# A change to a kernel

A Trainium2 kernel in raw Bass. Each change is traced through the code before it is run; then its result is given, and at the end why.

## The inputs

The reference program's inputs, by name, type and shape:

~~~text
x: float32 [32, 56, 256]
ctx_2048: float32 [32, 1500, 256]
mask_BxS2_ik0: int32 [32, 1500]
g_xattn: float32 [1]
g_ffn: float32 [1]
L0_xattn_Wq: float32 [256, 256]
L0_xattn_bq: float32 [256]
L0_xattn_Wk: float32 [256, 256]
L0_xattn_bk: float32 [256]
L0_xattn_Wv: float32 [256, 256]
L0_xattn_bv: float32 [256]
L0_xattn_Wo: float32 [256, 256]
L0_xattn_bo: float32 [256]
L0_xattn_ln_gamma: float32 [256]
L0_xattn_ln_beta: float32 [256]
L0_xattn_residual_scale: float32 []
L0_ffn_w_router: float32 [256, 8]
L0_ffn_w_fc: float32 [8, 256, 256]
L0_ffn_w_proj: float32 [8, 256, 256]
~~~

## The kernel

This version passes the check below. Parts that the changes do not touch are left out, as marked.

~~~python
import concourse.bass as bass
from concourse import mybir
from contextlib import ExitStack
B, S, D, T = 32, 56, 256, 1500
NH, HD = 16, 16
P = 128
KD = D // P
TC = 125
GC = 4
TG = TC * GC
NG = T // TG
NC = NG * GC
TOK = B * S
NT = TOK // P
NP = B // 2
PW = 2 * S
PG = 2 * NG
PC = 2 * NC
RT = 12
ST = 4
HS = NH // ST
HW = HS * HD
NE = 8
FT = 256
NF = TOK // FT
VW = HD + 1
PB = 6
# ... lines 28 to 34 stand in the diff
BIG = 3.0e38
# ... lines 36 to 42 stand in the diff
    AX = mybir.AxisListType
    with ExitStack() as ctx:
        def sem(name):
            return ctx.enter_context(nc.semaphore(name))
        def sb(name, shape, dt=fp32, scope=ctx):
            return scope.enter_context(nc.sbuf_tensor(name, shape, dt))
        def plain(ap):
            return ap.bitcast(fp32)
        def wait(eng, s, value):
            if not isinstance(value, int) or value > 0:
                eng.wait_ge(s, value)
        def step(f, e):
            return f * NE + e if isinstance(f, int) else None
        yT_hi = sb("yT_hi", [P, KD, TOK], fp32r)
        yT_lo = sb("yT_lo", [P, KD, TOK], fp32r)
        we_hi = sb("we_hi", [P, NW, KD, D], fp32r)
        we_lo = sb("we_lo", [P, NW, KD, D], fp32r)
        w_raw = sb("w_raw", [P, KD, D])
        wo = sb("wo", [P, KD, D])
# ... lines 62 to 68 stand in the diff
        tg = sb("tg", [P, 2])
        rs = sb("rs", [P, 1])
        held = [sb(f"held_{i}", [P, 1]) for i in range(3)]
        xq = sb("xq", [P, D])
        xn = sb("xn", [P, D])
        xr = sb("xr", [P, D])
# ... lines 75 to 84 stand in the diff
        var_e = [sb(f"var_e_{i}", [P, 1]) for i in range(3)]
        rstd = [sb(f"rstd_{i}", [P, 1]) for i in range(3)]
        att = ExitStack()
        wk_hi = sb("wk_hi", [P, KD, D], fp32r, scope=att)
# ... lines 89 to 129 left out
        ffn.close()
        sc_ps = ctx.enter_context(nc.psum_tensor("sc_ps", [P, 4, 512], fp32))
# ... lines 132 to 140 stand in the diff
        mask_in = sem("mask_in")
        wk_in = sem("wk_in")
# ... lines 143 to 161 left out
        k_lo = sem("k_lo")
        v_evac = sem("v_evac")
        q_step = sem("q_step")
        q_ready = sem("q_ready")
        scores_done = sem("scores_done")
        exp_done = sem("exp_done")
# ... lines 168 to 175 stand in the diff
        xT_done = sem("xT_done")
        qp_done = sem("qp_done")
# ... lines 178 to 185 stand in the diff
        op_done = sem("op_done")
        dlt_evac = sem("dlt_evac")
# ... lines 188 to 191 left out
        yt_done = sem("yt_done")
        yhi_done = sem("yhi_done")
        ylo_done = sem("ylo_done")
# ... lines 195 to 203 left out
        acc_in = [sem(f"acc_in{i}") for i in range(3)]
# ... lines 205 to 217 left out
        def _(sp):
            sp.dma_start(raw[:, 0, :, :], a["ctxT"][0]).then_inc(raw_in[0], 16)
            sp.dma_start(cst[:, :], a["cst"]).then_inc(cst_in, 16)
            sp.dma_start(wv[:, :, :], a["wv"]).then_inc(wv_in, 16)
            sp.dma_start(mask_i[0:TC, :], a["mask"]).then_inc(mask_in, 16)
            sp.dma_start(raw[:, 1, :, :], a["ctxT"][1]).then_inc(raw_in[1], 16)
            sp.dma_start(wr[:, :, :], a["wr"]).then_inc(wr_split, 16)
            sp.dma_start(wo[:, :, :], a["wo"]).then_inc(wo_in, 16)
# ... lines 226 to 247 stand in the diff
                    .then_inc(acc_in[part], 16)
                if part == 0:
                    pack(NP - 1)
            for f in range(NF):
                sp.wait_ge(acc_done, 2 * NE * (f + 1))
                sp.dma_start(out[:, 2 * f:2 * f + 2, :], acc[:, 2 * f:2 * f + 2, :]).then_inc(out_done, 16)
            sp.wait_ge(out_done, 16 * NF)
        @block.gpsimd
        def _(pool):
# ... lines 257 to 259 left out
            def inv_std(ln, i):
                pool.wait_ge(var_done[ln], i + 1)
                pool.tensor_tensor(rstd[ln][0:PW, :], var_e[ln][0:PW, :], mhalf[0:PW, :], ALU.pow)\
                    .then_inc(rstd_done[ln], 1)
            def x_plus_beta(i):
                pool.wait_ge(xr_in, 16 * i + 16)
                pool.tensor_tensor(xr[0:PW, :], xr[0:PW, :], bet[0:PW, :], ALU.add).then_inc(xb_done, 1)
            def expert_lo(i):
# ... lines 268 to 277 stand in the diff
                    inv_std(2, i - 1)
# ... lines 279 to 287 stand in the diff
                    at = step(f, e)
# ... lines 289 to 301 stand in the diff
            def mm3(ps, w_h, w_l, m_h, m_l, first, last):
                pe.matmul(ps, w_h, m_h, start=first, stop=False)
                pe.matmul(ps, w_h, m_l, start=False, stop=False)
                return pe.matmul(ps, w_l, m_h, start=False, stop=last)
            def k_proj(n, m, s, side=None):
# ... lines 307 to 312 left out
                for k in range(KD):
                    last = mm3(k_ps[:, m, 0:TG], wk_hi[:, k, ws], wk_lo[:, k, ws], c_hi[:, s, k, :], c_lo[:, s, k, :],
                               k == 0, k == KD - 1)
                last.then_inc(kproj_done, 1)
            def v_proj(n, half, s):
# ... lines 318 to 320 left out
                for j in range(2):
                    cs = slice((2 * half + j) * TC, (2 * half + j + 1) * TC)
                    for k in range(KD):
                        last = mm3(v_bank[0:TC, j * D:(j + 1) * D], c_hi[:, s, k, cs], c_lo[:, s, k, cs],
                                   wv_hi[:, k, :], wv_lo[:, k, :], k == 0, k == KD - 1)
                last.then_inc(vproj_done, 1)
# ... lines 327 to 337 stand in the diff
                else:
                    pe.wait_ge(kpart_done, 2 * (n - 1) + half + 1)
                    pe.wait_ge(vpart_done, 2 * (n - 1) + half + 1)
                k_rows = slice(part * HW, (part + 1) * HW)
# ... lines 342 to 362 left out
            def scores(i, c):
# ... lines 364 to 371 left out
                for m in range(KD):
                    for term, (k, q) in enumerate(((kh, q_hi), (kh, q_lo), (kl, q_hi))):
                        for r in range(2):
                            rows = slice(r * HW, (r + 1) * HW)
                            last = pe.matmul(sc_ps[0:TC, 2 * (c % 2) + r, m * HS * S:(m + 1) * HS * S],
                                             k[rows, g % 2, m, cs], q[rows, b, m, :, :], start=term == 0, stop=term == 2)
                last.then_inc(scores_done, 1)
            def pv(i, c):
# ... lines 380 to 385 left out
                for h in range(NH):
                    col, q = divmod(h, ST)
                    at = (h // HS % 2 * KD + h // (2 * HS)) * HS + h % HS
                    last = pe.matmul(o_ps[q * 32:q * 32 + VW, col * S:(col + 1) * S], vst[0:TC, c // GC % 2, c % GC, h, :],
# ... lines 390 to 420 stand in the diff
                both = logit_ps[part][:, t * 2 * NE:(t + 1) * 2 * NE]
                pe.matmul(both, yT_hi[:, 0, ts], wr_2[:, 0, :, :], start=True, stop=False, skip_group_check=True)
                for k in range(KD):
# ... lines 424 to 435 stand in the diff
                    more = not (final and q == PG - 1)
                    if first and q == 1:
                        pe.wait_ge(o_clear, 1)
# ... lines 439 to 446 stand in the diff
                    if first and q == 0:
                        pe.wait_ge(v_evac, 2)
                    scores(i, c + 1)
                    if not more:
                        pe.wait_ge(ylo_done, NP - 1)
                        pe.wait_ge(wr_split, 18)
                        pe.wait_ge(k_lo, KD * B * NG)
                        for t in range(RT):
# ... lines 455 to 475 stand in the diff
            x_transpose(0, first_side)
            pe.wait_ge(wq_in, 16)
            q_proj(0, first_side)
            pe.wait_ge(wlo_done, 1)
            k_proj(0, 0, 0)
            k_proj(0, 1, 0)
# ... lines 482 to 493 stand in the diff
                for m in range(KD):
                    ws = slice(m * P, (m + 1) * P)
                    for k in range(KD):
                        last = mm3(sc_ps[:, e % 2, m * FT:(m + 1) * FT], we_hi[:, 2 * e, k, ws], we_lo[:, 2 * e, k, ws],
                                   yT_hi[:, k, bass.ds(f * FT, FT)], yT_lo[:, k, bass.ds(f * FT, FT)], k == 0, k == KD - 1)
                last.then_inc(fc_done, 1)
            def proj(f, e):
# ... lines 501 to 503 left out
                for t in range(2):
                    ts = slice(t * P, (t + 1) * P)
                    for k in range(KD):
                        last = mm3(sc_ps[:, 2 + e % 2, t * D:(t + 1) * D], h_hi[:, e % NB, k, ts], h_lo[:, e % NB, k, ts],
                                   we_hi[:, 2 * e + 1, k, :], we_lo[:, 2 * e + 1, k, :], k == 0, k == KD - 1)
                last.then_inc(y2_done, 1)
            def experts(f, first=False):
                for e in range(NE):
# ... lines 512 to 529 stand in the diff
            pe.wait_ge(welo_done, NW)
            pe.wait_ge(exp_done, B * NC - 1)
            fc(0, 0)
            for d in range(GC, 0, -1):
# ... lines 534 to 540 stand in the diff
        @block.scalar
        def _(act):
# ... lines 543 to 547 left out
            def ctx_high(n, s, count):
# ... lines 549 to 551 left out
                act.activation(c_hi[:, s, :, :], raw[:, s, :, :], ACT.Copy).then_inc(ctx_hi, 1)
            def exps(i, c):
                n = i * PC + c
                act.wait_ge(scores_done, n + 1)
                wait(act, pv_done, n - PB + 1)
# ... lines 557 to 575 stand in the diff
                act.dma_start(w_raw[:, :, :], a["we"][bass.ds(i, 1)].squeeze(0)).then_inc(wraw_in, 16)
            def expert_hi(i):
                act.wait_ge(wraw_in, 16 * i + 16)
                act.activation(we_hi[:, bass.ds(i, 1), :, :].squeeze(1), w_raw[:, :, :], ACT.Copy).then_inc(wehi_done, 1)
            def load_xq(i):
                wait(act, xn_done, i)
                act.dma_start(xq[0:PW, :], a["x"][bass.ds(i * PW, PW), :]).then_inc(xq_in, 16)
            def load_xr(i):
                wait(act, x1_done, i)
                act.dma_start(xr[0:PW, :], a["x"][bass.ds(i * PW, PW), :]).then_inc(xr_in, 16)
            def store_x1(i):
                act.wait_ge(x1_done, i + 1)
                act.dma_start(x1_dram[bass.ds(i * PW, PW), :], x1[0:PW, :]).then_inc(x1_out, 16)
            def second_of_two(part):
# ... lines 590 to 600 stand in the diff
                        load_xr(i)
                        if not final:
# ... lines 603 to 615 stand in the diff
                        k_hi_evac(i * PG + q + 1, half, (q + 1) % 2)
                    if half == 0:
                        exps(i, 2 * u + 1)
                    if u == 1:
                        expert_hi(i)
                    if u == 11 and final:
                        second_of_two(0)
# ... lines 623 to 636 left out
            for m in range(KD):
# ... lines 638 to 646 stand in the diff
                    at = step(f, e)
                    act.wait_ge(fc_done, u + 1)
                    if not (first and e < 2):
                        act.wait_ge(sq_done, u - 1)
                    act.activation(h_relu[:, e % 2, :, :], sc_ps[:, e % 2, :].rearrange("p (m n) -> p m n", m=KD),
                                   ACT.Relu).then_inc(relu_done, 1)
                    act.wait_ge(sq_done, u + 1)
# ... lines 654 to 670 stand in the diff
        def _(dve):
# ... lines 672 to 676 left out
            def statistics(ln, i, src):
                dve.bn_stats(st6[ln][0:PW, :], src[0:PW, :]).then_inc(ln_step[ln], 1)
                dve.wait_ge(ln_step[ln], 2 * i + 1)
                dve.memset(held[ln][:, :], 0.0)
                dve.bn_aggr(mv[ln][0:PW, :], st6[ln][0:PW, :]).then_inc(ln_step[ln], 1)
                dve.wait_ge(ln_step[ln], 2 * i + 2)
# ... lines 683 to 688 stand in the diff
                dve.wait_ge(k_hi, KD * n + m + 1)
                dve.scalar_tensor_tensor(kl[:, s, m, :], k_ps[:, m, 0:TG], bk[:, m:m + 1], plain(kh[:, s, m, :]),
                                         ALU.add, ALU.subtract).then_inc(k_lo, 1)
# ... lines 692 to 695 left out
            def v_evac_step(n, half, s):
                v_bank = first_v[half] if isinstance(n, int) and n == 0 else v_ps
                dve.wait_ge(vproj_done, 2 * n + half + 1)
                wait(dve, pv_done, (n - 2) * GC + 2 * half + 2)
                shape = [TC, 2, NH, HD]
                dve.tensor_tensor(vst[0:TC, s, 2 * half:2 * half + 2, :, 0:HD],
# ... lines 702 to 708 stand in the diff
                                  bq[:, :].unsqueeze(2).to_broadcast([P, KD, PW]), ALU.add).then_inc(qT_done, 1)
            def q_split(i, b):
                n = 2 * i + b
                src = qT[:, :, b * S:(b + 1) * S]
                dve.wait_ge(qT_done, i + 1)
                wait(dve, q_ready, 2 * n)
                dve.tensor_copy(q_rnd[:, :, :], src).then_inc(q_step, 1)
                dve.wait_ge(q_step, 2 * n + 1)
                dve.tensor_tensor(q_rem[:, :, :], src, plain(q_rnd[:, :, :]), ALU.subtract).then_inc(q_step, 1)
            def q_high(i, b):
                n = 2 * i + b
                dve.wait_ge(q_step, 2 * n + 2)
                wait(dve, scores_done, NC * (n - 1))
                q_diagonal(q_hi, b, plain(q_rnd[:, :, :]))
            def q_low(i, b):
                dve.wait_ge(q_step, 2 * (2 * i + b) + 2)
                q_diagonal(q_lo, b, q_rem[:, :, :])
            def q_diagonal(dst, b, part):
                shape = [P, KD, HS, S]
                dve.tensor_tensor(dst[:, b, :, :, :], part.unsqueeze(2).to_broadcast(shape),
                                  hmask[:, :].unsqueeze(1).unsqueeze(3).to_broadcast(shape), ALU.mult).then_inc(q_ready, 1)
            def o_evac_step(i, b):
                dve.wait_ge(pv_done, NC * (2 * i + b + 1))
                if b == 0:
# ... lines 733 to 755 stand in the diff
                statistics(1, i, dlt)
            def x_after(i):
                normalised(1, i, dlt, dlt).then_inc(x1_step, 1)
                dve.wait_ge(x1_step, 2 * i + 1)
                dve.tensor_tensor(dlt[0:PW, :], dlt[0:PW, :], gam[0:PW, :], ALU.mult).then_inc(x1_step, 1)
                dve.wait_ge(x1_step, 2 * i + 2)
                dve.wait_ge(xb_done, i + 1)
                wait(dve, x1_out, 16 * i)
                dve.tensor_tensor(x1[0:PW, :], dlt[0:PW, :], xr[0:PW, :], ALU.add).then_inc(x1_done, 1)
            def x_after_statistics(i):
                dve.wait_ge(x1_done, i + 1)
# ... lines 767 to 773 stand in the diff
                shape = [P, t1 - t0, NE]
                revs = rev_e[:, :].unsqueeze(1).to_broadcast(shape)
                return t0, t1, revs, (lambda b: b[:, t0:t1].unsqueeze(2).to_broadcast(shape))
            def route_largest(part, top, pick):
# ... lines 778 to 804 left out
            def clip(i, c):
# ... lines 806 to 873 stand in the diff
            dve.wait_ge(xq_in, 16)
            statistics(0, 0, xq)
            normalised(0, 0, xn, xq).then_inc(xn_done, 1)
# ... lines 877 to 883 left out
            q_split(0, 0)
            q_high(0, 0)
            q_low(0, 0)
            dve.wait_ge(mask_in, 16)
# ... lines 888 to 894 stand in the diff
                v_evac_step(0, half, 0)
            dve.memset(o_ps[:, :], 0.0).then_inc(o_clear, 1)
            dve.memset(held[0][:, :], 0.0).then_inc(ylo_done, 1)
# ... lines 898 to 906 left out
            dve.wait_ge(wr_split, 17)
# ... lines 908 to 916 stand in the diff
                for t in range(2):
# ... lines 918 to 923 left out
            def experts(f, first=False):
                for e in range(NE):
                    u = f * NE + e
                    dve.wait_ge(relu_done, u + 1)
                    if not (first and e < 2):
                        dve.wait_ge(hlo_done, u - 1)
                    r = h_relu[:, e % 2, :, :]
                    dve.tensor_tensor(h_sq[:, e % 2, :, :], r, r, ALU.mult).then_inc(sq_done, 1)
                    if e >= 2:
                        accumulate(f, e - 2)
                    elif not first:
                        accumulate(f - 1, NE - 2 + e)
                    beside_experts(step(f, e))
            def beside_experts(at):
# ... lines 938 to 972 stand in the diff
def kernel(x, ctx_2048, mask_BxS2_ik0, g_xattn, g_ffn, L0_xattn_Wq, L0_xattn_bq, L0_xattn_Wk, L0_xattn_bk,
           L0_xattn_Wv, L0_xattn_bv, L0_xattn_Wo, L0_xattn_bo, L0_xattn_ln_gamma, L0_xattn_ln_beta,
           L0_xattn_residual_scale, L0_ffn_w_router, L0_ffn_w_fc, L0_ffn_w_proj):
    import numpy as np
# ... lines 977 to 985 left out
    wo = np.ascontiguousarray(np.asarray(L0_xattn_Wo).T.reshape(KD, 2, ST, HD, D).transpose(2, 1, 3, 0, 4))
    r = np.arange(P)
    arrays = {
# ... lines 989 to 991 left out
        "wk": rows(np.asarray(L0_xattn_Wk).T), "wv": rows(np.asarray(L0_xattn_Wv).T), "wq": rows(np.asarray(L0_xattn_Wq).T),
        "wo": wo.reshape(P, KD, D), "wr": rows(L0_ffn_w_router),
        "we": np.ascontiguousarray(np.stack([rows(L0_ffn_w_fc), rows(L0_ffn_w_proj)], 1).reshape(NW, P, KD, D)),
        "rows": np.concatenate([row(v) for v in (L0_xattn_bv, L0_xattn_bo, L0_xattn_ln_gamma, L0_xattn_ln_beta,
# ... lines 996 to 1002 stand in the diff
    }
    nc = bacc.Bacc("TRN2", target_bir_lowering=False, num_devices=1)
    args = {k: nc.dram_tensor(f"in_{k}", v.shape, mybir.dt.from_np(v.dtype), kind="ExternalInput").ap()
# ... lines 1006 to 1012 stand in the diff
~~~

## The check

Each version is built for the chip and then run in the instruction-level simulator with its race detector on. The run must end, and the outputs must be finite and agree with the reference within bounds. A version can fail by a data race, a semaphore race, a deadlock, NaN or inf, wrong values, a read of memory that it has not written, or a refusal by the build. The simulator fills memory that was never written with NaN and refuses most reads of bytes that still belong to an earlier tile.

## Change 1, to the kernel above

~~~diff
--- before.py
+++ after.py
@@ -28,7 +28,7 @@
 UN = PC // 2
 NW = 2 * NE
 NB = 4
-CST = (P, P, NE, HS, KD, KD)
+CST = (P, NE, HS, KD, KD)
 EPS = 1e-5
 EXP_HI = 5.184705528587072e21
 EXP_LO = 1.9287498479639178e-22
@@ -36,7 +36,7 @@
 FAR = 1.0e30
 SCALE = HD ** -0.5
 RES_SCALE_MAX = 0.3
-def gated_cross_attention_moe(nc, a, x1_dram, out):
+def gated_cross_attention_moe(nc, a, x1_dram, sums_dram, inv_dram, out):
     fp32, fp32r, i32 = mybir.dt.float32, mybir.dt.float32r, mybir.dt.int32
     ALU = mybir.AluOpType
     ACT = mybir.ActivationFunctionType
@@ -62,7 +62,7 @@
         wr = sb("wr", [P, KD, NE])
         wr_2 = sb("wr_2", [P, KD, 2, NE], fp32r)
         cst = sb("cst", [P, sum(CST)])
-        ident, sumsel, rev_e, hmask, bk, bq = (cst[:, sum(CST[:i]):sum(CST[:i + 1])] for i in range(len(CST)))
+        ident, rev_e, hmask, bk, bq = (cst[:, sum(CST[:i]):sum(CST[:i + 1])] for i in range(len(CST)))
         rowv = sb("rowv", [P, 4 * D + 3])
         bv, bo, gam, bet = (rowv[:, i * D:(i + 1) * D] for i in range(4))
         gates = rowv[:, 4 * D:4 * D + 3]
@@ -75,10 +75,8 @@
         dlt = sb("dlt", [P, D])
         x1 = sb("x1", [P, D])
         ctxo = sb("ctxo", [P, ST, PW])
-        sum_hi = sb("sum_hi", [P, ST, PW], fp32r)
-        sum_lo = sb("sum_lo", [P, ST, PW], fp32r)
-        sumsel_r = sb("sumsel_r", [P, P], fp32r)
         rec = sb("rec", [P, ST, PW])
+        sums = sb("sums", [ST * ST * PW // HD, HD])
         mhalf = sb("mhalf", [P, 1])
         st6 = [sb(f"st6_{i}", [P, 6]) for i in range(3)]
         mv = [sb(f"mv_{i}", [P, 2]) for i in range(3)]
@@ -132,9 +130,9 @@
         k_ps = ctx.enter_context(nc.psum_tensor("k_ps", [P, KD, 512], fp32))
         v_ps = ctx.enter_context(nc.psum_tensor("v_ps", [P, 512], fp32))
         o_ps = ctx.enter_context(nc.psum_tensor("o_ps", [P, 512], fp32))
-        side_ps = k_ps[:, 0, :]
-        logit_ps = [k_ps[:, 1, :], o_ps[:, :]]
-        first_side = sc_ps[:, 0, :]
+        side_ps = [k_ps[:, 1, 0:KD * PW], k_ps[:, 1, KD * PW:512]]
+        logit_ps = [k_ps[:, 0, :], o_ps[:, :]]
+        first_side = sc_ps[:, 0, 0:KD * PW]
         first_v = [v_ps[:, :], sc_ps[:, 3, :]]
         cst_in = sem("cst_in")
         row_in = sem("row_in")
@@ -168,8 +166,6 @@
         clip_done = sem("clip_done")
         pv_done = sem("pv_done")
         o_evac = sem("o_evac")
-        sum_split = sem("sum_split")
-        sel_done = sem("sel_done")
         xq_in = sem("xq_in")
         xn_done = sem("xn_done")
         xt_done = sem("xt_done")
@@ -178,8 +174,10 @@
         qT_done = sem("qT_done")
         xr_in = sem("xr_in")
         xb_done = sem("xb_done")
-        sum_done = sem("sum_done")
-        sum_evac = sem("sum_evac")
+        sums_out = sem("sums_out")
+        sums_in = sem("sums_in")
+        inv_out = sem("inv_out")
+        inv_in = sem("inv_in")
         rec_done = sem("rec_done")
         norm_done = sem("norm_done")
         packed = sem("packed")
@@ -226,22 +224,40 @@
             def load_group(n, s):
                 wait(sp, ctx_split, KD * (n - 1))
                 sp.dma_start(raw[:, s, :, :], a["ctxT"][bass.ds(n, 1)].squeeze(0)).then_inc(raw_in[s], 16)
+            def gather_sums(i):
+                sp.wait_ge(o_evac, 2 * i + 2)
+                sp.dma_start(sums_dram, ctxo[HD:P:32, :, :].rearrange("q c n -> q (c n)")).then_inc(sums_out, 16)
+                sp.wait_ge(sums_out, 16 * (i + 1))
+                sp.dma_start(sums[:, :], sums_dram.rearrange("q (j k) -> (q j) k", k=HD)).then_inc(sums_in, 16)
+            def spread_inverses(i):
+                sp.wait_ge(rec_done, i + 1)
+                sp.dma_start(inv_dram.rearrange("q (j k) -> (q j) k", k=HD), sums[:, :]).then_inc(inv_out, 16)
+                sp.wait_ge(inv_out, 16 * (i + 1))
+                wait(sp, op_done, i)
+                for q in range(ST):
+                    sp.dma_start(rec[q * 32:(q + 1) * 32, :, :].rearrange("p c n -> p (c n)"),
+                                 inv_dram[q:q + 1, :].squeeze(0).partition_broadcast(32)).then_inc(inv_in, 16)
             def pack(i):
                 sp.wait_ge(norm_done, i + 1)
                 for q in range(ST):
                     sp.dma_start(rec[q * 32 + HD:q * 32 + 2 * HD, 0:ST:2, :],
                                  rec[q * 32:q * 32 + HD, 1:ST:2, :]).then_inc(packed, 16)
+            def pair(i):
+                for q in range(PG):
+                    if q == 4:
+                        gather_sums(i - 1)
+                    load_group(i * PG + q, q % 2)
+                    if q == 4:
+                        spread_inverses(i - 1)
+                pack(i - 1)
             for n in range(2, PG):
                 load_group(n, n % 2)
-            for q in range(PG):
-                load_group(PG + q, q % 2)
+            pair(1)
             with sp.Fori(2, NP) as i:
-                for q in range(PG):
-                    load_group(i * PG + q, q % 2)
-                    if q == 0:
-                        pack(i - 2)
-            pack(NP - 2)
+                pair(i)
             sp.wait_ge(pv_done, B * NC)
+            gather_sums(NP - 1)
+            spread_inverses(NP - 1)
             for part, (t0, t1, pairs) in enumerate(((0, 2, NP - 1), (2, RT, NP - 1), (RT, NT, NP))):
                 sp.wait_ge(x1_out, 16 * pairs)
                 sp.dma_start(acc[:, t0:t1, :], x1_dram[t0 * P:t1 * P, :].rearrange("(t p) d -> p t d", p=P))\
@@ -268,10 +284,12 @@
                 pool.wait_ge(wehi_done, i + 1)
                 pool.tensor_tensor(we_lo[:, bass.ds(i, 1), :, :].squeeze(1), w_raw[:, :, :],
                                    plain(we_hi[:, bass.ds(i, 1), :, :].squeeze(1)), ALU.subtract).then_inc(welo_done, 1)
-            def pair(i, first=False, final=False):
+            def pair(i, first=False, late=False):
                 expert_lo(i)
-                if not final:
+                if first:
                     inv_std(0, i + 1)
+                if not late:
+                    inv_std(0, i + 2)
                 if not first:
                     x_plus_beta(i - 1)
                     inv_std(1, i - 1)
@@ -279,9 +297,10 @@
             inv_std(0, 0)
             pool.wait_ge(scale_done, 4)
             pair(0, first=True)
-            with pool.Fori(1, NP - 1) as i:
+            with pool.Fori(1, NP - 2) as i:
                 pair(i)
-            pair(NP - 1, final=True)
+            pair(NP - 2, late=True)
+            pair(NP - 1, late=True)
             def h_low(f):
                 for e in range(NE):
                     u = f * NE + e
@@ -289,13 +308,14 @@
                     pool.wait_ge(hhi_done, u + 1)
                     pool.tensor_tensor(h_lo[:, e % NB, :, :], h_sq[:, e % 2, :, :], plain(h_hi[:, e % NB, :, :]),
                                        ALU.subtract).then_inc(hlo_done, 1)
-                    if at == 5:
+                    if at == 7:
                         x_plus_beta(NP - 1)
                         inv_std(1, NP - 1)
-                    if at == 6:
+                    if at == 8:
                         inv_std(2, NP - 1)
             h_low(0)
-            with pool.Fori(1, NF) as f:
+            h_low(1)
+            with pool.Fori(2, NF) as f:
                 h_low(f)
         @block.tensor
         def _(pe):
@@ -327,11 +347,11 @@
             def kv_terms(s, k):
                 return ((wk_hi, c_hi[:, s, k, :]), (wk_hi, c_lo[:, s, k, :]), (wk_lo, c_hi[:, s, k, :])), \
                        ((c_hi[:, s, k, :], wv_hi), (c_hi[:, s, k, :], wv_lo), (c_lo[:, s, k, :], wv_hi))
-            def kv_part(n, half, s, part, side=None):
+            def kv_part(n, half, s, part, freed=()):
                 if part == 0:
                     if half == 0:
                         pe.wait_ge(ctx_split, KD * (n + 1))
-                    if side:
+                    for side in freed:
                         wait(pe, *side)
                     wait(pe, k_lo, KD * (n - 1) + half + 1)
                     wait(pe, v_evac, 2 * n + half)
@@ -390,31 +410,27 @@
                                      prob[0:TC, c % PB, at * S:(at + 1) * S], start=(c % NC == 0 and col == 0),
                                      stop=(c % NC == NC - 1), skip_group_check=True)
                 last.then_inc(pv_done, 1)
-            def x_transpose(i, bank=side_ps):
+            def x_transpose(i, bank=side_ps[0]):
                 pe.wait_ge(xn_done, i + 1)
                 for k in range(KD):
                     last = pe.transpose(bank[:, k * PW:(k + 1) * PW], xn[0:PW, k * P:(k + 1) * P], ident[0:PW, 0:PW])
                 last.then_inc(xt_done, 1)
-            def q_proj(i, bank=side_ps):
+            def q_proj(i, bank=side_ps[0]):
                 pe.wait_ge(xT_done, i + 1)
                 for m in range(KD):
                     for k in range(KD):
                         last = pe.matmul(bank[:, m * PW:(m + 1) * PW], wq[:, k, m * P:(m + 1) * P], xnT[:, k, :],
                                          start=(k == 0), stop=(k == KD - 1))
                 last.then_inc(qp_done, 1)
-            def spread_sums(i):
-                pe.wait_ge(sum_split, 4 * i + 4)
-                pe.matmul(side_ps[:, 0:ST * PW], sumsel_r[:, :], sum_hi[:, :, :], start=True, stop=False)
-                pe.matmul(side_ps[:, 0:ST * PW], sumsel_r[:, :], sum_lo[:, :, :], start=False, stop=True).then_inc(sum_done, 1)
             def out_proj(i):
                 pe.wait_ge(packed, 16 * ST * (i + 1))
                 for k in range(KD):
-                    last = pe.matmul(side_ps[0:PW, 0:D], rec[:, 2 * k, :], wo[:, k, :], start=(k == 0), stop=(k == KD - 1))
+                    last = pe.matmul(side_ps[1][0:PW, 0:D], rec[:, 2 * k, :], wo[:, k, :], start=(k == 0), stop=(k == KD - 1))
                 last.then_inc(op_done, 1)
             def y_transpose(i):
                 pe.wait_ge(y_done, i + 1)
                 for k in range(KD):
-                    last = pe.transpose(side_ps[:, k * PW:(k + 1) * PW], dlt[0:PW, k * P:(k + 1) * P], ident[0:PW, 0:PW])
+                    last = pe.transpose(side_ps[1][:, k * PW:(k + 1) * PW], dlt[0:PW, k * P:(k + 1) * P], ident[0:PW, 0:PW])
                 last.then_inc(yt_done, 1)
             def router(part, t):
                 ts = slice(t * P, (t + 1) * P)
@@ -424,12 +440,18 @@
                     pe.matmul(both[:, 0:NE], yT_lo[:, k, ts], wr_2[:, k, 0, :], start=False, stop=False, skip_group_check=True)
                 pe.matmul(both, yT_hi[:, 1, ts], wr_2[:, 1, :, :], start=False, stop=True, skip_group_check=True)\
                     .then_inc(lg_done, 1)
-            def pair(i, first=False, final=False):
-                freed = {}
+            def pair(i):
+                first, late, final = i == 0, i >= NP - 2, i == NP - 1
+                freed = {3: [], 5: []}
                 if not first:
-                    freed.update({0: (ylo_done, i), 2: (sum_evac, i), 8: (dlt_evac, i)})
+                    freed[3].append((dlt_evac, i))
+                    freed[5].append((ylo_done, i + 1))
                 if not final:
-                    freed.update({4: (xT_done, i + 2), 6: (qT_done, i + 2)})
+                    freed[3].append((qT_done, i + 2))
+                if not late:
+                    freed[5].append((xT_done, i + 3))
+                if first:
+                    freed[1] = [(xT_done, 2)]
                 for q in range(PG):
                     n = i * PG + q + 1
                     c, slot = GC * q, (q + 1) % 2
@@ -439,8 +461,9 @@
                     if not (first and q == 0):
                         for d in range(GC, 0, -1):
                             pv(*((i, c - d) if q > 0 else (i - 1, PC - d)))
+                    beside_pv(i, q, first, late, final)
                     if more:
-                        kv_part(n, 0, slot, 0, freed.get(2 * q))
+                        kv_part(n, 0, slot, 0)
                     scores(i, c)
                     if more:
                         kv_part(n, 0, slot, 1)
@@ -455,21 +478,21 @@
                             router(0, t)
                     scores(i, c + 2)
                     if more:
-                        kv_part(n, 1, slot, 0)
-                        pe.wait_ge(k_lo, KD * n + 1)
-                    beside_scores(i, q, first, final)
+                        kv_part(n, 1, slot, 0, freed.get(q, ()))
                     scores(i, c + 3)
                     if more:
                         kv_part(n, 1, slot, 1)
-            def beside_scores(i, q, first, final):
-                if q == 0 and not first:
-                    spread_sums(i - 1)
-                if q == 1 and not final:
-                    x_transpose(i + 1)
-                if q == 2 and not final:
+            def beside_pv(i, q, first, late, final):
+                if q in (3, 5) or (first and q == 1):
+                    pe.wait_ge(k_lo, KD * (i * PG + q + 1))
+                if first and q == 1:
+                    x_transpose(1)
+                if q == 3 and not final:
                     q_proj(i + 1)
                 if q == 3 and not first:
                     out_proj(i - 1)
+                if q == 5 and not late:
+                    x_transpose(i + 2)
                 if q == 5 and not first:
                     y_transpose(i - 1)
             pe.wait_ge(cst_in, 16)
@@ -482,12 +505,10 @@
             pe.wait_ge(wlo_done, 2)
             for half in range(2):
                 v_proj(0, half, 0)
-            pair(0, first=True)
+            pair(0)
             pe.wait_ge(wo_in, 16)
-            pe.wait_ge(sel_done, 1)
-            for i in range(1, NP - 1):
+            for i in range(1, NP):
                 pair(i)
-            pair(NP - 1, final=True)
             def fc(f, e):
                 u = f * NE + e
                 wait(pe, relu_done, u - 1)
@@ -512,18 +533,16 @@
                     at = step(f, e)
                     if not (first and e == 0):
                         fc(f, e)
-                    if at == 1:
-                        pe.wait_ge(ylo_done, NP)
-                        spread_sums(NP - 1)
                     if e >= 2:
                         proj(f, e - 2)
                     elif not first:
                         proj(f - 1, NE - 2 + e)
-                    if at == 5:
+                    if at == 7:
+                        pe.wait_ge(ylo_done, NP)
                         out_proj(NP - 1)
-                    if at == 9:
+                    if at == 11:
                         y_transpose(NP - 1)
-                    if at == 12:
+                    if at == 14:
                         pe.wait_ge(ylo_done, NP + 1)
                         for t in range(RT, NT):
                             router(1, t)
@@ -534,7 +553,8 @@
                 pv(NP - 1, PC - d)
             experts(0, first=True)
             experts(1)
-            with pe.Fori(2, NF) as f:
+            experts(2)
+            with pe.Fori(3, NF) as f:
                 experts(f)
             proj(NF - 1, NE - 2)
             proj(NF - 1, NE - 1)
@@ -557,19 +577,14 @@
                 act.activation(prob[0:TC, c % PB, :].rearrange("p (c n) -> p c n", c=2),
                                sc_ps[0:TC, 2 * (c % 2):2 * (c % 2) + 2, 0:NH * S // 2], ACT.Exp,
                                scale=SCALE, bias=m_bias[0:TC, bass.ds(n, 1)]).then_inc(exp_done, 1)
-            def x_transposed(i, bank=side_ps):
+            def x_transposed(i, bank=side_ps[0]):
                 act.wait_ge(xt_done, i + 1)
                 wait(act, qp_done, i)
                 act.activation(xnT[:, :, :], bank[:, 0:KD * PW].rearrange("p (k n) -> p k n", k=KD),
                                ACT.Copy).then_inc(xT_done, 1)
-            def sums_spread(i):
-                act.wait_ge(sum_done, i + 1)
-                wait(act, op_done, i)
-                act.activation(rec[:, :, :], side_ps[:, 0:ST * PW].rearrange("p (c n) -> p c n", c=ST),
-                               ACT.Copy).then_inc(sum_evac, 1)
             def y_transposed(i):
                 act.wait_ge(yt_done, i + 1)
-                act.activation(yT_hi[:, :, bass.ds(i * PW, PW)], side_ps[:, 0:KD * PW].rearrange("p (k n) -> p k n", k=KD),
+                act.activation(yT_hi[:, :, bass.ds(i * PW, PW)], side_ps[1][:, 0:KD * PW].rearrange("p (k n) -> p k n", k=KD),
                                ACT.Copy).then_inc(yhi_done, 1)
             def load_matrix(i):
                 wait(act, welo_done, i)
@@ -590,11 +605,13 @@
                 cols = slice(0, RT) if part == 0 else slice(RT, NT)
                 act.wait_ge(diff_done, part + 1)
                 act.activation(e21[:, cols], e21[:, cols], ACT.Exp).then_inc(e21_done, 1)
-            def pair(i, first=False, final=False):
+            def pair(i, first=False, late=False, final=False):
                 for u in range(UN):
                     q, half = divmod(u, 2)
-                    if u == 0 and not final:
+                    if first and u == 0:
                         load_xq(i + 1)
+                    if u == 2 and not late:
+                        load_xq(i + 2)
                     if u == 10:
                         if not first:
                             store_x1(i - 1)
@@ -603,13 +620,13 @@
                             load_matrix(i + 1)
                     if half == 0 and not (final and q >= PG - 2):
                         ctx_high(i * PG + q + 2, q % 2, i * NG + q // 2 + 2)
+                    if first and u == 2:
+                        x_transposed(1)
+                    if u == 10 and not late:
+                        x_transposed(i + 2)
+                    if u == 10 and not first:
+                        y_transposed(i - 1)
                     exps(i, 2 * u)
-                    if u == 1 and not first:
-                        sums_spread(i - 1)
-                    if u == 3 and not final:
-                        x_transposed(i + 1)
-                    if u == 11 and not first:
-                        y_transposed(i - 1)
                     if half == 1:
                         exps(i, 2 * u + 1)
                     if not (final and q == PG - 1):
@@ -638,9 +655,10 @@
                 k_hi_evac(0, m, 0)
             act.wait_ge(m_ready, 1)
             pair(0, first=True)
-            with act.Fori(1, NP - 1) as i:
+            with act.Fori(1, NP - 2) as i:
                 pair(i)
-            pair(NP - 1, final=True)
+            pair(NP - 2, late=True)
+            pair(NP - 1, late=True, final=True)
             def hidden(f, first=False):
                 for e in range(NE):
                     u = f * NE + e
@@ -654,17 +672,16 @@
                     if not (first and e < NB):
                         act.wait_ge(y2_done, u - NB + 1)
                     act.activation(h_hi[:, e % NB, :, :], h_sq[:, e % 2, :, :], ACT.Copy).then_inc(hhi_done, 1)
-                    if at == 0:
-                        sums_spread(NP - 1)
-                    if at == 7:
+                    if at == 9:
                         store_x1(NP - 1)
-                    if at == 9:
+                    if at == 11:
                         y_transposed(NP - 1)
-                    if at == 15:
+                    if at == 17:
                         second_of_two(1)
             hidden(0, first=True)
             hidden(1)
-            with act.Fori(2, NF) as f:
+            hidden(2)
+            with act.Fori(3, NF) as f:
                 hidden(f)
             act.wait_ge(x1_out, 16 * NP)
         @block.vector
@@ -683,6 +700,8 @@
                 dve.tensor_scalar(var_e[ln][0:PW, :], mv[ln][0:PW, 1:2], EPS, None, ALU.add).then_inc(var_done[ln], 1)
             def normalised(ln, i, dst, src):
                 dve.wait_ge(rstd_done[ln], i + 1)
+                if ln == 0:
+                    wait(dve, xt_done, i)
                 return dve.tensor_scalar(dst[0:PW, :], src[0:PW, :], mv[ln][0:PW, 0:1], rstd[ln][0:PW, :],
                                          ALU.subtract, ALU.mult)
             def k_lo_evac(n, m, s):
@@ -702,7 +721,7 @@
                                   v_bank[0:TC, :].rearrange("p (j h d) -> p j h d", j=2, h=NH),
                                   bv[0:TC, :].rearrange("p (h d) -> p h d", h=NH).unsqueeze(1).to_broadcast(shape),
                                   ALU.add).then_inc(v_evac, 1)
-            def q_evac(i, bank=side_ps):
+            def q_evac(i, bank=side_ps[0]):
                 dve.wait_ge(qp_done, i + 1)
                 wait(dve, q_step, 4 * i)
                 dve.tensor_tensor(qT[:, :, :], bank[:, 0:KD * PW].rearrange("p (m n) -> p m n", m=KD),
@@ -733,23 +752,15 @@
                     wait(dve, norm_done, i)
                 dve.tensor_copy(ctxo[:, :, b * S:(b + 1) * S],
                                 o_ps[:, 0:ST * S].rearrange("p (c n) -> p c n", c=ST)).then_inc(o_evac, 1)
-            def sums_split(i, b):
-                n, cols = 2 * i + b, slice(b * S, (b + 1) * S)
-                dve.wait_ge(o_evac, n + 1)
-                wait(dve, sum_done, i)
-                dve.tensor_copy(sum_hi[:, :, cols], ctxo[:, :, cols]).then_inc(sum_split, 1)
-                dve.wait_ge(sum_split, 2 * n + 1)
-                dve.tensor_tensor(sum_lo[:, :, cols], ctxo[:, :, cols], plain(sum_hi[:, :, cols]),
-                                  ALU.subtract).then_inc(sum_split, 1)
-            def inverse(i, col):
-                dve.wait_ge(sum_evac, i + 1)
-                dve.reciprocal(rec[:, col, :], rec[:, col, :]).then_inc(rec_done, 1)
+            def inverse(i):
+                dve.wait_ge(sums_in, 16 * (i + 1))
+                dve.reciprocal(sums[:, :], sums[:, :]).then_inc(rec_done, 1)
             def divide(i):
-                dve.wait_ge(rec_done, ST * (i + 1))
+                dve.wait_ge(inv_in, 16 * ST * (i + 1))
                 dve.tensor_tensor(rec[:, :, :], ctxo[:, :, :], rec[:, :, :], ALU.mult).then_inc(norm_done, 1)
             def delta(i):
                 dve.wait_ge(op_done, i + 1)
-                dve.scalar_tensor_tensor(dlt[0:PW, :], side_ps[0:PW, 0:D], rs[0:PW, 0:1], bo[0:PW, :],
+                dve.scalar_tensor_tensor(dlt[0:PW, :], side_ps[1][0:PW, 0:D], rs[0:PW, 0:1], bo[0:PW, :],
                                          ALU.mult, ALU.add).then_inc(dlt_evac, 1)
             def delta_statistics(i):
                 dve.wait_ge(dlt_evac, i + 1)
@@ -767,7 +778,7 @@
                 statistics(2, i, x1)
             def y_low(i):
                 dve.wait_ge(yhi_done, i + 1)
-                dve.tensor_tensor(yT_lo[:, :, bass.ds(i * PW, PW)], side_ps[:, 0:KD * PW].rearrange("p (k n) -> p k n", k=KD),
+                dve.tensor_tensor(yT_lo[:, :, bass.ds(i * PW, PW)], side_ps[1][:, 0:KD * PW].rearrange("p (k n) -> p k n", k=KD),
                                   plain(yT_hi[:, :, bass.ds(i * PW, PW)]), ALU.subtract).then_inc(ylo_done, 1)
             def route_parts(part):
                 t0, t1 = (0, RT) if part == 0 else (RT, NT)
@@ -806,68 +817,75 @@
                 dve.wait_ge(exp_done, i * PC + c + 1)
                 p = prob[0:TC, c % PB, :]
                 dve.tensor_scalar(p, p, EXP_LO, EXP_HI, ALU.max, ALU.min).then_inc(clip_done, 1)
-            def pair(i, first=False, final=False):
+            def pair(i, first=False, late=False, final=False):
                 for u in range(UN):
                     q, half = divmod(u, 2)
-                    before_clips(i, u, first, final)
+                    more = not (final and q == PG - 1)
+                    before_clips(i, u, first, late, final)
                     if not (final and q >= PG - 2):
                         ctx_low(i * PG + q + 2, half, q % 2)
-                    clip(i, 2 * u)
-                    if u == 11 and not first:
+                    if u == 10 and not first:
                         y_low(i - 1)
-                    if half == 1:
+                    if half == 0:
+                        if more:
+                            v_evac_step(i * PG + q + 1, half, (q + 1) % 2)
+                        clip(i, 2 * u)
+                        if more:
+                            k_lo_evac(i * PG + q + 1, half, (q + 1) % 2)
                         clip(i, 2 * u + 1)
-                    if not (final and q == PG - 1):
-                        v_evac_step(i * PG + q + 1, half, (q + 1) % 2)
-                        k_lo_evac(i * PG + q + 1, half, (q + 1) % 2)
-                    if half == 0:
+                    else:
+                        clip(i, 2 * u)
                         clip(i, 2 * u + 1)
-            def before_clips(i, u, first, final):
+                        if more:
+                            v_evac_step(i * PG + q + 1, half, (q + 1) % 2)
+                            k_lo_evac(i * PG + q + 1, half, (q + 1) % 2)
+            def x_statistics(i):
+                dve.wait_ge(xq_in, 16 * (i + 1))
+                statistics(0, i, xq)
+            def before_clips(i, u, first, late, final):
                 if u == 0:
+                    if first:
+                        x_statistics(1)
+                    q_split(i, 1)
                     if not first:
                         o_evac_step(i - 1, 1)
-                        sums_split(i - 1, 1)
-                    q_split(i, 1)
                 if u == 1:
+                    if first:
+                        normalised(0, 1, xn, xq).then_inc(xn_done, 1)
                     q_high(i, 1)
                 if u == 2:
-                    if not final:
-                        dve.wait_ge(xq_in, 16 * (i + 2))
-                        statistics(0, i + 1, xq)
                     q_low(i, 1)
                     if not first:
-                        inverse(i - 1, 0)
-                if u == 3:
-                    if not final:
-                        normalised(0, i + 1, xn, xq).then_inc(xn_done, 1)
+                        inverse(i - 1)
+                if u == 4:
                     if not first:
-                        inverse(i - 1, 1)
-                if u == 4 and not first:
-                    inverse(i - 1, 2)
-                    inverse(i - 1, 3)
-                if u == 5 and not first:
-                    divide(i - 1)
-                if u == 5 and not final:
-                    q_evac(i + 1)
+                        divide(i - 1)
+                    if not late:
+                        x_statistics(i + 2)
+                if u == 5 and not late:
+                    normalised(0, i + 2, xn, xq).then_inc(xn_done, 1)
                 if u == 6:
                     o_evac_step(i, 0)
-                    sums_split(i, 0)
-                if u == 6 and not final:
-                    q_split(i + 1, 0)
-                if u == 7 and not first:
-                    delta(i - 1)
-                if u == 7 and not final:
-                    q_high(i + 1, 0)
-                if u == 8:
+                    if not final:
+                        q_evac(i + 1)
+                    if not first:
+                        delta(i - 1)
+                if u == 7:
                     if not first:
                         delta_statistics(i - 1)
                     if not final:
-                        q_low(i + 1, 0)
-                if u == 9 and not first:
+                        q_split(i + 1, 0)
+                if u == 8 and not first:
                     x_after(i - 1)
-                    x_after_statistics(i - 1)
+                if u == 9:
+                    if not first:
+                        x_after_statistics(i - 1)
+                    if not final:
+                        q_high(i + 1, 0)
                 if u == 10 and not first:
                     normalised(2, i - 1, dlt, x1).then_inc(y_done, 1)
+                if u == 11 and not final:
+                    q_low(i + 1, 0)
                 if final and u == 11:
                     route_largest(0, top1, pick1)
                     route_largest(0, top2, pick2)
@@ -888,7 +906,6 @@
             dve.tensor_scalar(m_bias[0:TC, :], mask_i[0:TC, :], 0.5, -FAR, ALU.is_le, ALU.mult).then_inc(m_ready, 1)
             dve.wait_ge(row_in, 16)
             dve.wait_ge(ones_done, 2)
-            dve.tensor_copy(sumsel_r[:, :], sumsel[:, :]).then_inc(sel_done, 1)
             for m in range(KD):
                 k_lo_evac(0, m, 0)
             for half in range(2):
@@ -908,9 +925,10 @@
             dve.tensor_tensor(wr_2[:, :, 1, :], wr[:, :, :], plain(wr_2[:, :, 0, :]), ALU.subtract).then_inc(wr_split, 1)
             dve.wait_ge(scale_done, 4)
             pair(0, first=True)
-            with dve.Fori(1, NP - 1) as i:
+            with dve.Fori(1, NP - 2) as i:
                 pair(i)
-            pair(NP - 1, final=True)
+            pair(NP - 2, late=True)
+            pair(NP - 1, late=True, final=True)
             def accumulate(f, e):
                 u = f * NE + e
                 dve.wait_ge(y2_done, u + 1)
@@ -938,35 +956,34 @@
                 if at == 0:
                     route_weights(0)
                     o_evac_step(NP - 1, 1)
-                    sums_split(NP - 1, 1)
-                    inverse(NP - 1, 0)
-                    inverse(NP - 1, 1)
                 if at == 1:
-                    inverse(NP - 1, 2)
-                    inverse(NP - 1, 3)
+                    dve.wait_ge(acc_in[0], 16)
+                if at == 2:
+                    inverse(NP - 1)
+                if at == 4:
                     divide(NP - 1)
-                    dve.wait_ge(acc_in[0], 16)
-                if at == 5:
+                if at == 7:
                     delta(NP - 1)
                     delta_statistics(NP - 1)
-                if at == 6:
+                    dve.wait_ge(acc_in[1], 16)
+                if at == 8:
                     x_after(NP - 1)
                     x_after_statistics(NP - 1)
-                if at == 7:
+                if at == 9:
                     normalised(2, NP - 1, dlt, x1).then_inc(y_done, 1)
-                    dve.wait_ge(acc_in[1], 16)
-                if at == 10:
+                if at == 12:
                     y_low(NP - 1)
-                if at == 13:
+                if at == 15:
                     route_largest(1, top1, pick1)
-                if at == 14:
+                if at == 16:
                     route_largest(1, top2, pick2)
-                if at == 15:
+                if at == 17:
                     route_weights(1)
                     dve.wait_ge(acc_in[2], 16)
             experts(0, first=True)
             experts(1)
-            with dve.Fori(2, NF) as f:
+            experts(2)
+            with dve.Fori(3, NF) as f:
                 experts(f)
             accumulate(NF - 1, NE - 2)
             accumulate(NF - 1, NE - 1)
@@ -996,7 +1013,6 @@
                                                  g_xattn, g_ffn, L0_xattn_residual_scale)], 1),
         "cst": np.ascontiguousarray(np.concatenate([
             np.eye(P, dtype=np.float32),
-            (r[:, None] == r[None, :] // 32 * 32 + HD).astype(np.float32),
             np.tile(NE - np.arange(NE, dtype=np.float32), (P, 1)),
             (r[:, None] % HW // HD == np.arange(HS)[None, :]).astype(np.float32),
             np.asarray(L0_xattn_bk).reshape(KD, P).T, np.asarray(L0_xattn_bq).reshape(KD, P).T], 1)),
@@ -1006,7 +1022,9 @@
             for k, v in arrays.items()}
     out = nc.dram_tensor("out_y", (P, NT, D), mybir.dt.float32, kind="ExternalOutput").ap()
     x1_dram = nc.dram_tensor("x1_scratch", (TOK, D), mybir.dt.float32, kind="Internal").ap()
-    gated_cross_attention_moe(nc, args, x1_dram, out)
+    sums_dram = nc.dram_tensor("sums_scratch", (ST, ST * PW), mybir.dt.float32, kind="Internal").ap()
+    inv_dram = nc.dram_tensor("inv_scratch", (ST, ST * PW), mybir.dt.float32, kind="Internal").ap()
+    gated_cross_attention_moe(nc, args, x1_dram, sums_dram, inv_dram, out)
     got = run_bass_kernel_spmd(nc, [{f"in_{k}": v for k, v in arrays.items()}], core_ids=[0])
     y = got.results[0]["out_y"]
     return np.ascontiguousarray(y.transpose(1, 0, 2)).reshape(B, S, D)
~~~

### Trace

1. Hunks in order.
- `CST` and `cst`: `sumsel` is dropped from both the slices and the host array. The signature gains `sums_dram` and `inv_dram`.
- SBUF: `sum_hi`, `sum_lo` and `sumsel_r` go, and `sums` [4*4*112/16 = 112, 16] comes.
- PSUM: `side_ps` becomes two column ranges of `k_ps` bank 1, 0:224 and 224:512. `logit_ps[0]` moves to bank 0.
- Semaphores: `sum_split`, `sel_done`, `sum_done` and `sum_evac` go; `sums_out`, `sums_in`, `inv_out` and `inv_in` come.
- SP: `gather_sums`, `spread_inverses`, a new `pair`, and both helpers for `NP - 1` before the `acc` loads.
- Pool: `inv_std(0, ...)` runs one pair further ahead, and the tail moves to steps 7 and 8.
- PE: `freed` becomes lists per q, `beside_scores` becomes `beside_pv`, and the tail steps move to 7, 11 and 14.
- ACT: the `xq` load and `x_transposed` are a pair ahead, `sums_spread` is gone, and the tail moves to 9, 11 and 17.
- DVE: `normalised` waits `xt_done`, `inverse` and `divide` are rewritten, `before_clips` is reordered, and the tail in `beside_experts` moves.
- Host: two scratch tensors.

2. Constants: NG = 3, NC = 12, PG = 6, PC = 24, UN = 12, NP = 16, NF = 7, NE = 8, ST = 4, PW = 112.

3. Shapes. `ctxo[HD:P:32, :, :]` takes partitions 16, 48, 80 and 112, with 448 columns each, which matches `sums_dram` (4, 448). `(q j) k` with k=16 gives 4*28 = 112 rows, which matches `sums`. Each of the four broadcasts fills 32 partitions of `rec` with one row of 448. The partition step is in dim 0 only. The sizes agree, and the waits on `sums_out` and `inv_out` put each DRAM read after its write has landed.

4. Does the SP order hold in a middle pair, i = 5? Loads 30 to 33 need splits through group 31. DVE does group 31 in pair 4 at q=5. `gather_sums(4)` waits `o_evac` 10, which is given at u=0 of pair 5. Load 34 needs group 32, split at u=0 and 1. `spread_inverses(4)` waits `rec_done` 5, given at u=2, and `op_done` 4, given in PE pair 4. DVE `divide(4)` at u=4 waits `inv_in` 64*5 = 320. Nothing at u=3 depends on that spread. Load 35 needs group 33, split at u=3, and then `pack(4)` follows `norm_done` 5. PE `out_proj(4)` at q=3 waits `packed`. This cycle of handoffs closes in every middle trip.

5. First trips. SP `pair(1)` loads group 6 after group 4 is split and group 9 after group 7, all within DVE pair 0. `gather_sums(0)` then waits `o_evac` 2, given at pair 1, u=0. In pair 0, DVE `x_statistics(1)` waits `xq_in` 32, issued by ACT at u=0 through `load_xq(1)`. That load waits `xn_done` 1, given before the pair. `load_xq(2)` at u=2 waits `xn_done` 2, given by DVE at u=1. Pool supplies `inv_std(0, 1)` and then `inv_std(0, 2)`, matching DVE u=1 and u=5. These counts meet.

6. Is the K bank free when side work enters it? At q=3, `pe.wait_ge(k_lo, KD * (i * PG + q + 1))` covers every group before n = 6i+4. The half-1 projection then waits `dlt_evac` i and `qT_done` i+2. At q=5 it waits `ylo_done` i+1 (one is the extra increment of the memset) and `xT_done` i+3. The K matmuls are therefore ordered against the side evacuations.

7. Are the two halves of bank 1 safe against each other? At q=3, `q_proj(i + 1)` fires `qp_done`, and PE goes on to `out_proj(i - 1)`, which waits only `packed`. DVE `q_evac(i + 1)` at u=6 reads bank 1, columns 0:224, once `qp_done` arrives. No printed wait holds `out_proj` until `qT_done`. The same applies at q=5: `x_transpose(i + 2)` releases ACT's read while `y_transpose(i - 1)` writes columns 224 and up. The Trainium skill's PSUM page says a TensorE write and another engine's read of one bank and quadrant collide even at disjoint columns. This is an exposed bank conflict from pair 1 on. Whether it overlaps depends on timing: `packed` may already be complete, or may come late. It stays as a possible finding.

8. Now the tail on SP, in program order:
`sp.wait_ge(pv_done, B * NC)`, `gather_sums(NP - 1)`, `spread_inverses(NP - 1)`, then the loop that issues the DMAs with `.then_inc(acc_in[part], 16)`.
`gather_sums(15)` waits `o_evac` 32. DVE gives that at step 0 through `o_evac_step(NP - 1, 1)`. The sums then reach `sums`, and `sums_in` becomes 256.

9. `spread_inverses(15)` begins with `sp.wait_ge(rec_done, i + 1)`, so it needs 16. `rec_done` rises only in `inverse`, by 1 per call. Pairs 1 to 15 call `inverse(i - 1)`, so it stands at 15 after pair 15. The sixteenth increment comes from `inverse(NP - 1)` in `beside_experts`, at `at == 2`.

10. Does DVE reach `at == 2`? Its `experts(0, first=True)` calls `beside_experts(step(f, e))` with at = 0, 1, 2 in order. At `at == 1` stands `dve.wait_ge(acc_in[0], 16)`. That semaphore is incremented by the SP loop's part 0, which comes after `spread_inverses(NP - 1)` on the same sequencer. SP waits for `rec_done` 16, and DVE waits for `acc_in[0]` 16 before the instruction that supplies it. Each holds the other.

11. Could something else raise `acc_in[0]`? Its printed increment is only the one in the SP loop, and the earlier order of that loop, straight after `pv_done`, is what let the old `at == 1` wait pass. In the old tail the inverses waited only on ACT's `sum_evac`, not on SP. The declaration is a per-part list, zero at start. No other printed increment exists, so the cycle stands whatever the timing.

12. Remaining places. The PE tail at 7 waits `packed`, which SP never issues for pair 15; with DVE held, PE, ACT and Pool stop too. `ylo_done` NP at step 7 is met by pair 15's `y_low(14)`. `acc_in[1]` at 7 would come after `pack`, which depends on `divide` at 4, and that order would be sound.

13. Weighing: the shared bank 1 may collide earlier in pair 1, but that depends on timing and on how the detector counts disjoint columns. The SP and DVE cycle at expert steps 1 and 2 is certain on every schedule. The forecast is a deadlock in the tail, with SP on `rec_done` 16 and DVE on `acc_in[0]` 16.

Verdict before the run: it deadlocks (chance of passing: 3 in 100).

### Result

The version failed with a data race.

~~~text
PsumBankConflict: PSUM bank conflict (core 0): DVE READ(k_ps) and the earlier PE WRITE(k_ps) both use PSUM bank 5, partitions 0-31, and nothing orders them: the earlier instruction is PE instruction #1712 and engine DVE is only synchronized with PE instructions through #1710.
Prior Instruction I-2290 :  PE Matmult out=[dt.float32@k_ps_set+736:[[1024, 112], [1, 256]]] in=[dt.float32@wo_set+256:[[512, 128], [1, 256]], dt.float32@rec_set+224:[[448, 128], [1, 112]]] start_tensor_calc=False stop_tensor_calc=True tile_size=(128, 128) tile_position=(0, 0)  update:S[op_done]++1
Current Instruction I-22821 : DVE TensorTensor wait:S[q_step]>=R[DVE_tmp_22818] out=[dt.float32@qT_set:[[224, 128], [1, 224]]] in=[dt.float32@k_ps_set+512:[[1024, 128], [1, 224]], dt.float32@cst_set+142:[[144, 128], [1, 2], [0, 112]]] op=AluOpType.add  update:S[qT_done]++1
~~~

## Trying a fix

Step 7 found it: `out_proj` (prior, `op_done`) writes `k_ps` bank 5 while `q_evac` (current, `qT_done`) reads it; PE #1710 is likely the last `q_proj` matmul. Its `y_transpose` twin and the `acc_in[0]` deadlock of steps 8 to 11 also need curing.

~~~diff
--- before.py
+++ after.py
@@ -491,8 +491,12 @@
                     q_proj(i + 1)
                 if q == 3 and not first:
+                    if not final:
+                        pe.wait_ge(qT_done, i + 2)
                     out_proj(i - 1)
                 if q == 5 and not late:
                     x_transpose(i + 2)
                 if q == 5 and not first:
+                    if not late:
+                        pe.wait_ge(xT_done, i + 3)
                     y_transpose(i - 1)
             pe.wait_ge(cst_in, 16)
@@ -958,7 +962,6 @@
                     o_evac_step(NP - 1, 1)
                 if at == 1:
+                    inverse(NP - 1)
                     dve.wait_ge(acc_in[0], 16)
-                if at == 2:
-                    inverse(NP - 1)
                 if at == 4:
                     divide(NP - 1)
~~~

Each second writer of bank 1 now waits until the first result has been read. DVE reaches `q_evac` and ACT reaches `x_transposed` before work that needs PE's later scores, so neither wait closes a cycle. `inverse(NP - 1)` raises `rec_done` to 16 before DVE waits on `acc_in[0]`, still ahead of `accumulate(0, 0)`. The remaining risk is a fault in the left-out waits that the bank conflict hid. Chance of passing: 80 in 100.

The patched version passed the check.

The passing run confirms the three edits of the two hunks together and proves none of them alone; the patched version was not run on a chip. The two PE waits are real order, so the patch cures the fault. Bank 1 gives up the overlap of `out_proj` with `q_evac`, and of `y_transpose` with `x_transposed`. At step 1, DVE now waits for the sums' trip through DRAM before it waits for `acc_in[0]`. The passing run showed no other fault.

## Why change 1 failed

The deciding rule comes from the Trainium skill's PSUM page: an engine may not access a bank and quadrant that TensorE may be writing, disjoint columns included. The column split of `side_ps` therefore keeps the bytes apart, but does not allow the two accesses to overlap in time.

Before the change, the wait for `qT_done` i + 2 in the `kv_part` of q == 3 stood between `q_proj(i + 1)` at q == 2 and `out_proj(i - 1)`. The transposes stood at q == 1 and q == 5, with the wait for `xT_done` between them. A chip would be harmed whenever the accesses overlap: the page gives an error status and wrong data read. How often they overlap was not run.

The trace in hindsight. Step 7 found the exact pair, `q_evac(i + 1)` against `out_proj(i - 1)`, and its ACT sibling. It then filed them as "a possible finding", and step 13 ranked a cycle in the tail above them. It assumed that the race needs real overlap and that disjoint columns might be excused. The page cited in step 7 had already excluded the second point. For the first, the message objects that "nothing orders them". The unordered pair recurs from pair 1 to pair 14, all before the tail, which the printed code showed.

The cycle in steps 9 to 11 follows from the printed lines, but the first run stopped before it could show. The patched version does not have it: `inverse(NP - 1)` now stands ahead of the wait for `acc_in[0]` at step 1. No run had that cycle as its failure.

To carry over. When two scratch areas share a PSUM bank and a quadrant, check for every evacuation that it is ordered against each access by another engine to either area, not only behind its own producer. Rank such a missing order in the main loop ahead of a certain deadlock in the tail.
